# A change to a kernel

A Trainium2 kernel in raw Bass. Each change is traced through the code before it is run; then its result is given, and at the end why.

## The inputs

From the reference program:

~~~python
kernel_name = 'mk_conv_seq_d1_conv_nchw32_0fd8ea'
_drawn_inputs = setup_inputs
def setup_inputs(seed: int = 0):
    np.random.seed(seed)
    _w = jnp.asarray
    def _rec_inputs():
        import jax
        import jax.numpy as jnp
        _gk = jax.random.key(seed)
        x = -7.109e-05 + 0.9999 * jax.random.normal(jax.random.fold_in(_gk, 1), (8, 32, 512, 512), jnp.float32)
        return x
    x = _rec_inputs()
    def _L0_conv_setup():
        import jax, jax.numpy as jnp
        import numpy as np
        from jax import lax
        B, CIN, COUT, H, W, K, KS = (8, 32, 32, 512, 512, 4, 3)
        EPS = 1e-05
        key = jax.random.key(seed)
        ks = jax.random.split(key, 4)
        x = jax.random.normal(ks[0], (B, CIN, H, W), jnp.float32)
        kernels = jax.random.normal(ks[1], (K, COUT, CIN, KS, KS), jnp.float32) * 0.05
        w_att = jax.random.normal(ks[2], (K, CIN), jnp.float32) * 0.1
        b_att = jax.random.normal(ks[3], (K,), jnp.float32) * 0.01
        gamma = jnp.ones((COUT,), jnp.float32)
        beta = jnp.zeros((COUT,), jnp.float32)
        return {'x': x, 'kernels': kernels, 'w_att': w_att, 'b_att': b_att, 'gamma': gamma, 'beta': beta}
    _L0_conv_all = _L0_conv_setup()
    _L0_conv_in = {k: v for k, v in _L0_conv_all.items() if k in ('kernels', 'w_att', 'b_att', 'gamma', 'beta', )}
    del _L0_conv_all
    return {
        "x": x,
        "L0_conv_kernels": _L0_conv_in["kernels"],
        "L0_conv_w_att": _L0_conv_in["w_att"],
        "L0_conv_b_att": _L0_conv_in["b_att"],
        "L0_conv_gamma": _L0_conv_in["gamma"],
        "L0_conv_beta": _L0_conv_in["beta"],
    }
def setup_inputs(seed=0):
    import zlib
    import numpy as np
    out = dict(_drawn_inputs(seed))
    spreads = {'L0_conv_gamma': (1.0, 0.2), 'L0_conv_beta': (0.0, 0.1)}
    factors = {'L0_conv_w_att': 56.985, 'L0_conv_b_att': 4.224}
    for name, (base, spread) in spreads.items():
        noise = np.random.default_rng([zlib.crc32(name.encode()), seed]).standard_normal(out[name].shape)
        drawn = base * np.exp(spread * noise) if base else spread * noise
        out[name] = jnp.asarray(drawn.astype(out[name].dtype))
    for name, factor in factors.items():
        out[name] = (out[name] * factor).astype(out[name].dtype)
    return out
~~~

## The kernel

This version passes the check below. Parts that the changes do not touch are left out, as marked.

~~~python
from contextlib import ExitStack
import concourse.bass as bass
from concourse import mybir
ALU = mybir.AluOpType
ACT = mybir.ActivationFunctionType
AX_X = mybir.AxisListType.X
F32 = mybir.dt.float32
F32R = mybir.dt.float32r
P = 128
EPS = 1e-5
def dynamic_conv_batchnorm_relu(
    nc: bass.Bass,
# ... lines 13 to 19 left out
):
    B, CI, H, W = x.shape
    K, CO, _, KS, _ = kernels.shape
    assert (CI, CO, KS) == (32, 32, 3) and K * CO == P
    TAPS = KS + 1
# ... lines 25 to 35 stand in the diff
    RING_OUT = 3
    RING_IN = 4
    QUAD = 4
    UNITS = CO // QUAD
    ALL_UNITS = B * UNITS
    STRETCH = WIN * X
    UNIT = QUAD * FLAT
    HALVES = 2
    WARM = 16
    assert TILES % 2 == 0 and CI == TILES
    with ExitStack() as ctx:
        def sb(name, shape, dt=F32):
            return ctx.enter_context(nc.sbuf_tensor(name, shape, dt))
        def sem(name):
            return ctx.enter_context(nc.semaphore(name))
        PITCH = TILES * WIN * X + 1024
# ... lines 52 to 88 stand in the diff
        att = sb("att", [P, K])
        stats = sb("stats", [P, CHUNKS, 6])
        triples = sb("triples", [P, B + 1, 3])
        count = sb("count", [P, 1])
# ... lines 93 to 107 left out
        ps = ctx.enter_context(nc.psum_tensor("ps", [P, 8, BANK], F32))
# ... lines 109 to 111 left out
        x_loaded = [sem(f"x_loaded{i}") for i in range(2)]
# ... lines 113 to 115 left out
        half_loaded = {key: sem(f"half_loaded{key[0]}_{key[1]}") for key in early_half}
        out_written = [sem(f"out_written{i}") for i in range(RING_OUT)]
        tail_written = sem("tail_written")
        pool_summed = sem("pool_summed")
        last_summed = sem("last_summed")
        last_half_loaded = sem("last_half_loaded")
        zeros_set = sem("zeros_set")
# ... lines 123 to 128 stand in the diff
        taps_turned = sem("taps_turned")
        w_each_done = sem("w_each_done")
# ... lines 131 to 134 left out
        w_sum_chain = sem("w_sum_chain")
        w_head_ready = sem("w_head_ready")
# ... lines 137 to 147 stand in the diff
        aggr_done = sem("aggr_done")
        fin_chain = sem("fin_chain")
# ... lines 150 to 153 left out
        varsum_ready = sem("varsum_ready")
# ... lines 155 to 160 stand in the diff
            step(b, 0, 0)
            step(b, 1, 1)
            with eng.Fori(1, TILES // 2 - 1) as j:
                step(b, 2 * j, 0)
# ... lines 165 to 174 left out
        def fixed(v):
            return isinstance(v, int)
# ... lines 177 to 189 left out
        def writes_until(slot, n, half=0):
# ... lines 191 to 193 left out
        def _(sp):
            def load_channel(b, c, slot, signal):
                src = x[bass.ds(b, 1), bass.ds(c, 1), :, :].rearrange("b c (p h) w -> (b c p) (h w)", p=P)
                sp.dma_start(arena[:, slot, :], src).then_inc(signal, 16)
# ... lines 198 to 222 stand in the diff
                    load_channel(0, 4 * u + s, s, first_loaded[s])
            def raw_of(n, pieces):
                b, u = n // UNITS, n % UNITS
                i = b // (B // 2)
                src = raws[i][b - i * B // 2, QUAD * G * u:QUAD * G * (u + 1), 0:TILES * STRETCH]
                return src.rearrange("(c q) (t h x) -> c h t q x", c=QUAD, t=TILES, h=pieces)
            def read(n, only=None):
                slot = (n - 1) % RING_IN
                src = raw_of(n, 1)
                for c in range(QUAD) if only is None else [only]:
                    dst = read_tile[slot][c:P:QUAD, :].rearrange("p (q x) -> p q x", q=G)
                    sp.dma_start(dst, src[c, 0, :, :, :]).then_inc(read_loaded[slot], 16)
            def read_whole(n):
                slot = (n - 1) % RING_IN
                src = raw_of(n, 1)[:, 0, :, :, :].rearrange("c t q x -> t c q x")
                sp.dma_start(read_tile[slot].rearrange("p (q x) -> p q x", q=G), src).then_inc(read_loaded[slot], 16)
# ... lines 239 to 255 stand in the diff
                    sp.wait_ge(pool_summed, CI * (b + 1) + c - 1)
                    load_channel(b + 1, c, 2 + s, pool_loaded[s])
            def sample(b, i):
                if fixed(b) and b == B - 1:
# ... lines 260 to 270 left out
            def last_sample(b):
                early = [(0, 0, c) for c in range(QUAD)] + [(n, None, c) for n in (1, 2) for c in range(QUAD)]
                for t in range(TILES):
                    tile(b, t, t % 2, [])
# ... lines 275 to 280 stand in the diff
                        n, half, c = early[t - 2]
                        if half is None:
                            read(n, c)
# ... lines 284 to 290 stand in the diff
            read_half(4, 0)
            sp.wait_ge(pair_done, PAIRS * B * TILES)
            read_half(3, 1)
            read_half(4, 1)
            for i in range(2):
                sp.wait_ge(raw_written[i], 16 * B * TILES // 2)
            for n in range(1 + RING_IN, ALL_UNITS - 1):
                sp.wait_ge(normalised, steps_until(n - RING_IN + 1))
                read_whole(n)
            n = ALL_UNITS - 1
            sp.wait_ge(normalised, steps_until(n - RING_IN + 1))
            src = raw_of(n, HALVES)
            for half in range(HALVES):
                signal = last_half_loaded if half else read_loaded[(n - 1) % RING_IN]
                for c in range(QUAD):
                    dst = read_tile[(n - 1) % RING_IN][c:P:QUAD, :].rearrange("p (q h x) -> p h q x", q=G, h=HALVES)
                    sp.dma_start(dst[:, half, :, :], src[c, half, :, :, :]).then_inc(signal, 16)
            for slot in range(RING_OUT):
                sp.wait_ge(out_written[slot], 16 * writes_until(slot, ALL_UNITS - 2))
            sp.wait_ge(tail_written, 16 * TAIL_WRITES)
# ... lines 311 to 318 stand in the diff
            pool.wait_ge(consts_set, 2)
            nc.gpsimd.affine_select(out=ident[:, :], in_=ident[:, :], compare_op=ALU.not_equal, fill=1.0,
                                    base=0, pattern=[[-1, P]], channel_multiplier=1).then_inc(consts_set, 1)
            for off in range(G):
                pool.wait_ge(same_channel_set, 1 + off)
                nc.gpsimd.affine_select(out=same_channel[:, :, :], in_=same_channel[:, :, :],
# ... lines 325 to 338 stand in the diff
                nc.scalar.activation(arena[:, slot, :], arena[:, slot, :], ACT.Copy,
                                     accum_out=sums[:, bass.ds(c, 1)]).then_inc(pool_summed, 1)
            def sum_next(b, c, s):
                act.wait_ge(pool_loaded[s], 8 * (CI * (b - 1) + c - s) + 16)
                sum_channel(c, 2 + s)
            def exponentials(b):
# ... lines 345 to 366 stand in the diff
                nc.scalar.activation(raw_tile[:, slot, 4 * half:4 * half + 4, :].rearrange("p w c -> p (w c)"),
                                     ps[:, bank:bank + 2, :].rearrange("p a n -> p (a n)"),
                                     ACT.Copy).then_inc(raw_copied, 1)
            def write_raw(b, t, slot, i):
                act.wait_ge(raw_copied, PAIRS * (TILES * b + t) + PAIRS)
                dst = raws[i][bass.ds(b - i * B // 2, 1), :, bass.ds(WIN * X * t, WIN * X)]
                dst = dst.rearrange("b p x -> (b p) x")
                act.dma_start(dst, raw_tile[:, slot, :, :].rearrange("p w x -> p (w x)")).then_inc(raw_written[slot], 16)
            params = [(watt[:, :, :], w_att), (batt[:, :], b_att), (gam[:, :], gamma), (bet[:, :], beta)]
            for c in range(CI):
# ... lines 377 to 379 left out
                if c == 0:
                    act.dma_start(k_raw[:, :, :, :], kernels.rearrange("k o i u v -> (k o) i u v")).then_inc(kernels_loaded, 16)
                if 4 <= c < 4 + len(params):
                    to, of = params[c - 4]
                    act.dma_start(to, of.partition_broadcast(P)).then_inc(params_loaded, 16)
# ... lines 385 to 412 stand in the diff
                    copy_pair(n, 1, slot)
                    write_raw(b, t, slot, i)
            def pool_next(b, t, slot):
                if fixed(b) and b == B - 1:
                    return
                if fixed(t) and t == 0:
# ... lines 419 to 426 stand in the diff
            act.wait_ge(scale_ready, 2)
# ... lines 428 to 434 stand in the diff
                b, u = n // UNITS, n % UNITS
                return out[b, QUAD * u:QUAD * (u + 1), :, :].rearrange("c (t h k r) x -> h k t c (r x)", t=TILES, h=HALVES, k=parts)
            done = 0
            for n in range(ALL_UNITS):
                u = n % UNITS
                slot = (n - 1) % RING_IN
# ... lines 441 to 447 stand in the diff
                            act.wait_ge(read_loaded[slot], 16 * sum(reads_of(m) for m in range(1, n + 1) if (m - 1) % RING_IN == slot))
                        elif n == ALL_UNITS - 1:
                            act.wait_ge(last_half_loaded, 16 * QUAD)
                        if n == ALL_UNITS - 1:
                            act.wait_ge(normalised, steps_until(n))
# ... lines 453 to 459 stand in the diff
                    else:
                        out_slot = (HALVES * n + half) % RING_OUT
                        to = out_half[out_slot]
                        if HALVES * n + half >= RING_OUT:
                            act.wait_ge(out_written[out_slot], 16 * writes_until(out_slot, n, half))
# ... lines 465 to 467 left out
                    dst = rows_of(n, parts)
                    rows = WIN // 2 // parts
                    for k in range(parts):
# ... lines 471 to 478 left out
                        act.dma_start(dst[half, k, :, :, :], to[:, UNIT // 2 // parts * k:UNIT // 2 // parts * (k + 1)]).then_inc(
# ... lines 480 to 510 stand in the diff
                dve.wait_ge(pool_total, b + 1)
                nc.vector.tensor_scalar(pooled[:, :], ps[:, 3, 0:CI], 1.0 / (H * W), None,
                                        ALU.mult).then_inc(pool_total_read, 1)
                dve.wait_ge(pool_total_read, b + 1)
                nc.vector.tensor_tensor(prod[:, :, :], watt[:, :, :],
                                        pooled[:, :].unsqueeze(1).to_broadcast([P, K, CI]),
                                        ALU.mult).then_inc(att_chain, 1)
                dve.wait_ge(att_chain, k0 + 1)
                nc.vector.tensor_reduce(logit[:, :], prod[:, :, :], AX_X, ALU.add).then_inc(att_chain, 1)
                dve.wait_ge(att_chain, k0 + 2)
                nc.vector.tensor_tensor(logit[:, :], logit[:, :], batt[:, :], ALU.add).then_inc(att_chain, 1)
                dve.wait_ge(att_chain, k0 + 3)
                nc.vector.tensor_reduce(small[:, 2:3], logit[:, :], AX_X, ALU.max).then_inc(att_chain, 1)
                dve.wait_ge(att_chain, k0 + 4)
                nc.vector.tensor_scalar(small[:, 0:1], small[:, 2:3], -1.0, None, ALU.mult).then_inc(logits_ready, 1)
            def combine(b):
                k0 = W_SUM_STEPS * b
                dve.wait_ge(exp_ready, b + 1)
                nc.vector.reciprocal(small[:, 3:4], small[:, 1:2]).then_inc(w_sum_chain, 1)
                dve.wait_ge(w_sum_chain, k0 + 1)
                nc.vector.tensor_scalar(att[:, :], expo[:, :], small[:, 3:4], None, ALU.mult).then_inc(w_sum_chain, 1)
                if fixed(b) and b == 0:
                    dve.wait_ge(w_each_done, 1)
                for k in range(K):
                    one = w_each[:, k, :, :, :, :].rearrange("p s o r f -> p (s o r f)")
                    dve.wait_ge(w_sum_chain, k0 + 2 + k)
                    if k == 0:
                        last = nc.vector.tensor_scalar(w_sum[:, :], one, att[:, 0:1], None, ALU.mult)
                    else:
                        last = nc.vector.scalar_tensor_tensor(out=w_sum[:, :], in0=one, scalar=att[:, k:k + 1],
                                                              in1=w_sum[:, :], op0=ALU.mult, op1=ALU.add)
                    last.then_inc(w_sum_chain, 1)
            def split_w_rest(b):
                dve.wait_ge(w_head_ready, b + 1)
                if not fixed(b) or b > 0:
                    dve.wait_ge(pair_done, PAIRS * TILES * b)
# ... lines 547 to 566 stand in the diff
                    last = nc.vector.bn_stats(stats[:, bass.ds(4 * t + 2 * half + a, 1), :].rearrange("p o s -> p (o s)"),
                                              raw_tile[:, slot, 4 * half + 2 * a:4 * half + 2 * a + 2, :]
                                              .rearrange("p w c -> p (w c)"))
                last.then_inc(stats_done, 1)
# ... lines 571 to 587 left out
            for of, to in ((gam, unit_gamma), (bet, unit_beta)):
                for c in range(QUAD):
                    if c == 0:
                        last = nc.vector.tensor_scalar(to[:, :], of[:, 0:CO:QUAD], quarter_of[:, 0:1], None, ALU.mult)
                    else:
                        dve.wait_ge(affine_set, steps)
                        last = nc.vector.scalar_tensor_tensor(out=to[:, :], in0=of[:, c:CO:QUAD], scalar=quarter_of[:, c:c + 1],
                                                              in1=to[:, :], op0=ALU.mult, op1=ALU.add)
                    last.then_inc(affine_set, 1)
                    steps += 1
            dve.wait_ge(same_channel_set, 1 + G)
            nc.vector.tensor_reduce(unit_of[:, :], same_channel[:, :, 0].rearrange("p (u c) -> p u c", c=QUAD), AX_X,
                                    ALU.add).then_inc(affine_set, 1)
            nc.vector.tensor_reduce(row_quarter[:, :], same_channel[:, :, 0].rearrange("p (u c) -> p c u", c=QUAD), AX_X,
                                    ALU.add).then_inc(affine_set, 1)
# ... lines 603 to 639 stand in the diff
            pair_stats(B * TILES - 1, TILES - 1, 1, 1)
            aggregate(B, CHUNKS - 2, CHUNKS, PAIRS * TILES * B)
# ... lines 642 to 648 left out
            dve.wait_ge(affine_set, 2 * QUAD + 3)
# ... lines 650 to 667 left out
            link(nc.vector.tensor_tensor(square, unit_scale[:, :], mean, ALU.mult))
# ... lines 669 to 682 stand in the diff
                first = fixed(b) and b == 0
                last = nc.tensor.matmul(ps[:, 3, 0:CI], ones[:, :], sums[:, :], start=True, stop=not first)
                if first:
# ... lines 686 to 750 stand in the diff
            pe.wait_ge(same_channel_set, 1 + G)
            pe.wait_ge(mean_ready, 1)
            pe.wait_ge(raw_copied, PAIRS * B * TILES)
            sel = same_channel[:, :, :].rearrange("p c g -> p (c g)")
            nc.tensor.matmul(ps[:, 0, 0:1], sel, total[:, 0:1], start=True, stop=True).then_inc(meansum_ready, 1)
# ... lines 756 to 775 left out
~~~

## The check

Each version is built for the chip and then run in the instruction-level simulator with its race detector on. The run must end, and the outputs must be finite and agree with the reference within bounds. A version can fail by a data race, a semaphore race, a deadlock, NaN or inf, wrong values, a read of memory that it has not written, or a refusal by the build. The simulator fills memory that was never written with NaN and refuses most reads of bytes that still belong to an earlier tile. The race detector takes semaphore waits and drains, with what follows from them, as order. Queue order serves between TensorE's matmuls and transposes, except in the row-tile case below; on another engine it does not order a compute instruction's write after an earlier compute instruction's read, whatever the distance. It also counts as data races, when nothing orders them, two engines on one PSUM bank and 32-partition quadrant, reads included; two matmuls from different row tiles of one tiling mode into one bank and quadrant; and two Pool instructions in which different Q7 cores both read or both write the same 16 partitions, the cores being counted from each operand's start partition. A wait on an engine's compute instruction covers its earlier compute instructions. Most reads of SBUF or PSUM bytes last written under another tensor's name are refused, padding included.

## Change 1, to the kernel above

~~~diff
--- before.py
+++ after.py
@@ -25,11 +25,10 @@
     X = W // 2
     WIN = 8
     TILES = H // (2 * WIN)
-    LOADED = WIN // 2 + 1
     PAIRS = 2
     G = P // CI
-    ROW = 2 * (X + 16)
-    ODD = X + 16
+    HALF = P // 2
+    QUARTER_ROWS = WIN // 2
     FLAT = H * W // P
     BANK = 512
     CHUNKS = TILES * 4
@@ -52,37 +51,49 @@
         raws = [nc.dram_tensor(f"raw_conv{i}", [B // 2, P, PITCH], F32, kind="Internal").ap() for i in range(2)]
         arena = sb("arena", [P, 4, FLAT])
         raw_tile = arena[:, 0:2, :].rearrange("p s (w c) -> p s w c", w=WIN)
-        x_tile = sb("x_tile", [P, 2, LOADED, W])
+        x_tile = sb("x_tile", [P, 2, QUARTER_ROWS, W])
+        x_top = sb("x_top", [HALF, W])
+        zeros = x_top[0:CI, :]
+        spread_x = sb("spread_x", [P, 2, WIN, X + 1])
         ahead = sb("ahead", [P, 2, UNIT])
-        head = sb("head", [P, 2, WIN + 1, ROW], F32R)
-        rest = sb("rest", [P, 2, WIN + 1, ROW], F32R)
+        head = sb("head", [P, 2, 2 * WIN + 1, X], F32R)
+        rest = sb("rest", [P, 2, 2 * WIN + 1, X], F32R)
         w_head = sb("w_head", [P, TAPS, P], F32R)
         w_rest = sb("w_rest", [P, TAPS, P], F32R)
-        w_sum = sb("w_sum", [P, TAPS * P])
         w_each = ahead[:, 1, 0:K * TAPS * CO * 4].rearrange("p (k s o r f) -> p k s o r f", k=K, s=TAPS, o=CO, r=2)
+        def by_row(flat):
+            return flat.rearrange("p (r y) -> p r y", r=2)
+        def rows_in(tensor, first, last):
+            return tensor[:, :, first:last, :].rearrange("p r w c -> p r (w c)").bitcast(F32)
         def as_unit(tensor):
-            flat = tensor[:, :, :, :].rearrange("p s w c -> p (s w c)").bitcast(F32)
-            return flat[:, 0:UNIT]
+            return tensor[:, :, :, :].rearrange("p r w c -> p (r w c)").bitcast(F32)[:, X:X + UNIT]
         read_tile = [ahead[:, 0, :], ahead[:, 1, :], as_unit(head), as_unit(rest)]
         flat_x = x_tile[:, :, :, :].rearrange("p s v x -> p (s v x)")
         out_half = [arena[:, 2 * i:2 * i + 2, :].rearrange("p s x -> p (s x)") for i in range(2)]
         out_half += [flat_x[:, 0:UNIT // 2]]
-        early_half = {(0, 0): arena[:, 2:4, :].rearrange("p s x -> p (s x)"), (0, 1): flat_x[:, 0:UNIT // 2]}
+        early_half = {(0, 0): arena[:, 2:4, :], (0, 1): by_row(flat_x)}
         for unit, tensor in ((3, head), (4, rest)):
             for half in range(2):
-                early_half[unit, half] = tensor[:, half, :, :].rearrange("p w c -> p (w c)").bitcast(F32)[:, 0:UNIT // 2]
+                early_half[unit, half] = rows_in(tensor, WIN * half, WIN * (half + 1))
         k_raw = ahead[:, 0, 0:CI * KS * KS].rearrange("p (i u v) -> p i u v", i=CI, u=KS)
-        k_rows = ahead[:, 0, FLAT:FLAT + 2 * KS * P].rearrange("p (r v g i) -> p r v g i", r=2, v=KS, g=G)
-        ident = ahead[:, 0, 2 * FLAT:2 * FLAT + P]
-        ones = sb("ones", [P, P])
+        PADDED = KS + 2
+        k_pad = ahead[:, 0, FLAT:FLAT + PADDED * PADDED * CI].rearrange("p (v u i) -> p v u i", v=PADDED, u=PADDED)
+        k_rows = ahead[:, 0, 3 * FLAT:3 * FLAT + 4 * PADDED * 2 * CI].rearrange("p (n v u i) -> p n v u i", n=4, v=PADDED, u=2)
+        in_ahead = [2 * FLAT]
+        def early_only(size):
+            in_ahead[0] += size
+            return ahead[:, 0, in_ahead[0] - size:in_ahead[0]]
+        ident = early_only(P)
+        ones = early_only(P)
+        w_sum = early_only(TAPS * P)
+        watt = early_only(K * CI).rearrange("p (k i) -> p k i", k=K)
+        prod = early_only(K * CI).rearrange("p (k i) -> p k i", k=K)
+        spread_top = early_only(X + 1)
         same_channel = sb("same_channel", [P, CO, G])
-        zeros = sb("zeros", [CI, W])
         sums = sb("sums", [P, CI])
         last_sum = sb("last_sum", [P, 1])
         pooled = sb("pooled", [P, CI])
-        watt = sb("watt", [P, K, CI])
         batt = sb("batt", [P, K])
-        prod = sb("prod", [P, K, CI])
         logit = sb("logit", [P, K])
         small = sb("small", [P, 4])
         expo = sb("expo", [P, K])
@@ -123,6 +134,7 @@
         consts_set = sem("consts_set")
         same_channel_set = sem("same_channel_set")
         buffers_set = sem("buffers_set")
+        k_pad_set = sem("k_pad_set")
         k_rows_set = sem("k_rows_set")
         quarter_of_set = sem("quarter_of_set")
         affine_set = sem("affine_set")
@@ -137,11 +149,14 @@
         w_rest_ready = sem("w_rest_ready")
         w_head_used = sem("w_head_used")
         att_chain = sem("att_chain")
+        top_loaded = sem("top_loaded")
+        first_spread = sem("first_spread")
+        x_spread = sem("x_spread")
         head_ready = sem("head_ready")
+        rest_unshifted = sem("rest_unshifted")
         rest_ready = sem("rest_ready")
-        odd_head_low_ready = sem("odd_head_low_ready")
-        odd_head_up_ready = sem("odd_head_up_ready")
-        odd_rest_ready = sem("odd_rest_ready")
+        top_ready = sem("top_ready")
+        first_bank_done = sem("first_bank_done")
         pair_done = sem("pair_done")
         raw_copied = sem("raw_copied")
         stats_done = sem("stats_done")
@@ -155,6 +170,7 @@
         sqrt_ready = sem("sqrt_ready")
         scale_ready = sem("scale_ready")
         normalised = sem("normalised")
+        WEIGHT_BLOCKS = [(d, a, ro, fo) for d in range(2) for a in range(2) for ro in range(2) for fo in range(2)]
         ATT_STEPS = 4
         W_SUM_STEPS = 2 + K
         def tiles_of_sample(eng, b, step):
@@ -198,25 +214,27 @@
             for c in range(4):
                 load_channel(0, c, c, first_loaded[c])
             def load_x(b, t, slot):
-                top, bottom = fixed(t) and t == 0, fixed(t) and t == TILES - 1
-                def rows(g, v0, v1):
-                    dst = x_tile[g * CI:(g + 1) * CI, slot, v0:v1, :]
-                    if (top and g == 0 and v0 == 0) or (bottom and g == 1 and v0 == LOADED - 1):
+                bottom = fixed(t) and t == TILES - 1
+                def rows(h, r, v0, v1):
+                    at = h * HALF + r * CI
+                    dst = x_tile[at:at + CI, slot, v0:v1, :]
+                    if bottom and h == 1 and r == 1 and v0 == QUARTER_ROWS - 1:
                         src = zeros[:, :].unsqueeze(1)
                     else:
-                        at = 2 * WIN * t + 4 * v0 - (4 if g == 0 else 0)
-                        src = x[bass.ds(b, 1), :, bass.ds(at, 4 * (v1 - v0)), :]
-                        src = src.rearrange("b c (v o) x -> (b c) v o x", o=4)[:, :, (g - 1) % 4, :]
+                        top_row = 2 * WIN * t + WIN * h + 2 * v0 + 2 * r
+                        src = x[bass.ds(b, 1), :, bass.ds(top_row, 2 * (v1 - v0)), :]
+                        src = src.rearrange("b c (v o) x -> (b c) v o x", o=2)[:, :, 1 - r, :]
                     sp.dma_start(dst, src).then_inc(x_loaded[slot], 16)
-                for v in range(0, LOADED - 1, 2):
-                    for g in (0, 2, 1, 3):
-                        if top and g == 0 and v == 0:
-                            rows(g, 0, 1)
-                            rows(g, 1, 2)
+                if fixed(t) and t == 0:
+                    src = x[bass.ds(b, 1), :, 0:1, :].rearrange("b c v x -> (b c) (v x)")
+                    sp.dma_start(x_top[CI:2 * CI, :], src).then_inc(top_loaded, 16)
+                for v in range(0, QUARTER_ROWS, 2):
+                    for h, r in ((0, 0), (1, 0), (0, 1), (1, 1)):
+                        if bottom and h == 1 and r == 1:
+                            rows(h, r, *((0, 3) if v == 0 else (3, 4)))
                         else:
-                            rows(g, v, v + 2)
-                for g in (0, 1):
-                    rows(g, LOADED - 1, LOADED)
+                            rows(h, r, v, v + 2)
+            load_x(0, 0, 0)
             with sp.Fori(1, CI // 4) as u:
                 for s in range(4):
                     sp.wait_ge(pool_summed, 4 * u + s - 3)
@@ -239,17 +257,20 @@
             def read_half(n, half, only=None):
                 src = raw_of(n, HALVES)
                 for c in range(QUAD) if only is None else [only]:
-                    dst = early_half[n, half][c:P:QUAD, :].rearrange("p (q x) -> p q x", q=G)
-                    sp.dma_start(dst, src[c, half, :, :, :]).then_inc(half_loaded[n, half], 16)
+                    dst = early_half[n, half][c:P:QUAD, :, :].rearrange("p r (f x) -> p r f x", f=2)
+                    for r in range(2):
+                        sp.dma_start(dst[:, r, :, :], src[c, half, :, 2 * r:2 * r + 2, :]).then_inc(half_loaded[n, half], 16)
             def tile(b, t, slot, channels):
                 n = TILES * b + t
                 if fixed(n) and n == 0:
-                    sp.wait_ge(zeros_set, 2)
+                    return
+                if fixed(n) and n == 2:
+                    sp.wait_ge(first_spread, 1)
+                if not fixed(n) or n >= 3:
+                    sp.wait_ge(x_spread, n - 2)
+                load_x(b, t, slot)
                 if fixed(n) and n == 1:
                     sp.wait_ge(last_summed, 1)
-                if not fixed(n) or n >= 2:
-                    sp.wait_ge(rest_ready, n - 1)
-                load_x(b, t, slot)
                 if fixed(b) and b == B - 1:
                     return
                 for c, s in channels:
@@ -275,6 +296,9 @@
                     if t == 2:
                         sp.wait_ge(pool_summed, CI * B)
                         sp.wait_ge(w_sum_chain, W_SUM_STEPS * B)
+                        sp.wait_ge(w_head_ready, B)
+                        sp.wait_ge(w_rest_ready, B)
+                        sp.wait_ge(rest_ready, TILES * (B - 1) + 1)
                         for i in range(2):
                             sp.wait_ge(raw_written[i], 16 * TILES // 2)
                     if 2 <= t < 2 + len(early):
@@ -284,7 +308,7 @@
                         else:
                             read_half(n, half, c)
             all_samples(sp, sample)
-            sp.wait_ge(rest_ready, B * TILES)
+            sp.wait_ge(x_spread, B * TILES - 1)
             read_half(0, 1)
             sp.wait_ge(pair_done, PAIRS * (B * TILES - 1))
             read_half(3, 0)
@@ -311,8 +335,7 @@
         @block.gpsimd
         def _(pool):
             nc.gpsimd.memset(zeros[:, :], 0.0).then_inc(zeros_set, 1)
-            nc.gpsimd.memset(x_tile[2 * CI:P, :, LOADED - 1, :], 0.0).then_inc(zeros_set, 1)
-            pool.wait_ge(zeros_set, 2)
+            pool.wait_ge(zeros_set, 1)
             nc.gpsimd.memset(ones[:, :], 1.0).then_inc(consts_set, 1)
             nc.gpsimd.memset(ident[:, :], 0.0).then_inc(consts_set, 1)
             nc.gpsimd.memset(same_channel[:, :, :], 0.0).then_inc(same_channel_set, 1)
@@ -325,14 +348,15 @@
                                         compare_op=ALU.not_equal, fill=1.0 / G, base=-off,
                                         pattern=[[-G, CO], [0, G]],
                                         channel_multiplier=1).then_inc(same_channel_set, 1)
-        def split_view(t, slot):
-            return t[:, slot, 0:WIN + 1:2, :].rearrange("p w (f c) -> p w f c", f=2)[:, :, :, 0:X]
-        def x_view(slot):
-            return x_tile[:, slot, :, :].rearrange("p w (c f) -> p w f c", f=2)
-        def upper_of_odd(t, slot):
-            return t[2 * CI:P, slot, 1:WIN:2, :], t[0:2 * CI, slot, 2:WIN + 1:2, :].bitcast(F32)
-        def lower_of_odd(t, slot):
-            return t[0:2 * CI, slot, 1:WIN:2, :], t[2 * CI:P, slot, 0:WIN:2, :].bitcast(F32)
+        def column_halves(tile):
+            return tile.rearrange("p v (c f) -> p f v c", f=2)
+        def spread_of(slot, h, f):
+            to = spread_x[f * HALF:(f + 1) * HALF, slot, QUARTER_ROWS * h:QUARTER_ROWS * (h + 1), f:f + X]
+            return to, column_halves(x_tile[h * HALF:(h + 1) * HALF, slot, :, :])[:, f, :, :]
+        def top_spread_of(f):
+            return spread_top[f * HALF:(f + 1) * HALF, f:f + X], x_top[:, :].rearrange("p (c f) -> p f c", f=2)[:, f, :]
+        def x_count(b, t, slot):
+            return TILES // 2 * 128 * b + 64 * (t - slot) + 128
         @block.scalar
         def _(act):
             def sum_channel(c, slot):
@@ -345,22 +369,27 @@
                 act.wait_ge(logits_ready, b + 1)
                 nc.scalar.activation(expo[:, :], logit[:, :], ACT.Exp, bias=small[:, 0:1],
                                      accum_out=small[:, 1:2]).then_inc(exp_ready, 1)
-            def split_head(b, t, slot):
+            def spread_rows(b, t, slot):
+                n = TILES * b + t
+                if not fixed(n) or n >= 2:
+                    act.wait_ge(rest_ready, n - 1)
+                if fixed(t) and t == 0:
+                    act.wait_ge(top_loaded, 16 * b + 16)
+                    for f in range(2):
+                        to, of = top_spread_of(f)
+                        nc.scalar.activation(to, of, ACT.Copy)
                 act.wait_ge(x_loaded[slot], x_count(b, t, slot))
-                nc.scalar.activation(split_view(head, slot), x_view(slot), ACT.Copy).then_inc(head_ready, 1)
-            def x_count(b, t, slot):
-                first = 16 if slot == 0 else 0
-                return (TILES // 2 * 160 + first) * b + 80 * (t - slot) + 160 + first
+                for h in range(2):
+                    for f in range(2):
+                        to, of = spread_of(slot, h, f)
+                        last = nc.scalar.activation(to, of, ACT.Copy)
+                last.then_inc(x_spread, 1)
             def split_w_head(b):
                 act.wait_ge(w_sum_chain, W_SUM_STEPS * (b + 1))
                 if not fixed(b) or b > 0:
                     act.wait_ge(w_head_used, b)
                 nc.scalar.activation(w_head[:, :, :].rearrange("p s m -> p (s m)"), w_sum[:, :],
                                      ACT.Copy).then_inc(w_head_ready, 1)
-            def copy_head(n, slot):
-                act.wait_ge(head_ready, n + 1)
-                to, of = lower_of_odd(head, slot)
-                nc.scalar.activation(to, of, ACT.Copy).then_inc(odd_head_low_ready, 1)
             def copy_pair(n, half, slot):
                 act.wait_ge(pair_done, PAIRS * n + half + 1)
                 bank = 4 * slot + 2 * half
@@ -385,28 +414,33 @@
             nc.scalar.activation(arena[:, 3, 0:FLAT // 2], arena[:, 3, 0:FLAT // 2], ACT.Copy,
                                  accum_out=sums[:, CI - 1:CI]).then_inc(pool_summed, 1)
             exponentials(0)
-            act.wait_ge(zeros_set, 2)
-            split_head(0, 0, 0)
+            act.wait_ge(x_loaded[1], x_count(0, 1, 1))
+            for f in range(2):
+                to, of = spread_of(1, 0, f)
+                nc.scalar.activation(to, of, ACT.Copy)
             split_w_head(0)
-            copy_head(0, 0)
+            for f in range(2):
+                to, of = spread_of(1, 1, f)
+                last = nc.scalar.activation(to, of, ACT.Copy)
+            last.then_inc(x_spread, 1)
             def step(b, t, slot, i):
                 n = TILES * b + t
                 other = 1 - slot
                 if not (fixed(t) and t == 0):
                     copy_pair(n - 1, 1, other)
                     write_raw(b, t - 1, other, i)
-                last = fixed(n) and n == B * TILES - 1
-                if not last:
-                    if fixed(t) and t == TILES - 1:
-                        split_head(b + 1, 0, other)
-                    else:
-                        split_head(b, t + 1, other)
-                    copy_head(n + 1, other)
+                if fixed(t) and t >= TILES - 2:
+                    if not (fixed(b) and b == B - 1):
+                        spread_rows(b + 1, slot, slot)
+                else:
+                    spread_rows(b, t + 2, slot)
                 pool_next(b, t, slot)
                 if not fixed(n) or n >= 2:
                     act.wait_ge(raw_written[slot], 8 * (n - slot))
                     act.wait_ge(stats_done, PAIRS * n - 2)
                 copy_pair(n, 0, slot)
+                if fixed(t) and t == TILES - 2 and not (fixed(b) and b == B - 1):
+                    exponentials(b + 1)
                 if fixed(t) and t == TILES - 1:
                     if not (fixed(b) and b == B - 1):
                         split_w_head(b + 1)
@@ -419,8 +453,6 @@
                     act.wait_ge(pool_total, b + 1)
                 for c, s in pooled_beside(t, slot):
                     sum_next(b + 1, c, s)
-                if fixed(t) and t == TILES - 2:
-                    exponentials(b + 1)
             all_samples(act, lambda b, i: tiles_of_sample(act, b, lambda b, t, slot: step(b, t, slot, i)))
             act.wait_ge(varsum_ready, 1)
             nc.scalar.activation(by_unit[:, 2, :], by_unit[:, 1, :], ACT.Sqrt).then_inc(sqrt_ready, 1)
@@ -428,7 +460,7 @@
             def natural(tensor):
                 return tensor.rearrange("p (w r c f) -> p f r w c", r=2, f=2, c=X)
             def planes(tensor, rows):
-                return tensor.rearrange("p (r f w x) -> p f r w x", r=2, f=2, w=rows)
+                return tensor.rearrange("p r (f w x) -> p f r w x", f=2, w=rows)
             for i in range(2):
                 act.wait_ge(raw_written[i], 16 * B * TILES // 2)
             def rows_of(n, parts):
@@ -441,7 +473,7 @@
                 tail = n - (ALL_UNITS - 2)
                 for half in range(HALVES):
                     if (n, half) in early_half:
-                        act.wait_ge(half_loaded[n, half], 16 * QUAD)
+                        act.wait_ge(half_loaded[n, half], 16 * 2 * QUAD)
                         source = planes(early_half[n, half], WIN // 2)
                     else:
                         if half == 0:
@@ -453,7 +485,7 @@
                             act.dma_start(rows_of(n - 1, 1)[half, 0, :, :, :],
                                           ahead[:, 0, UNIT // 2 * half:UNIT // 2 * (half + 1)]).then_inc(tail_written, 16)
                         rows = slice(WIN // 2 * half, WIN // 2 * (half + 1))
-                        source = planes(read_tile[slot], WIN)[:, :, :, rows, :]
+                        source = planes(by_row(read_tile[slot]), WIN)[:, :, :, rows, :]
                     if tail >= 0:
                         act.wait_ge(normalised, steps_until(n))
                         to = ahead[:, tail, UNIT // 2 * half:UNIT // 2 * (half + 1)]
@@ -480,31 +512,30 @@
                             tail_written if tail >= 0 else out_written[out_slot], 16)
         @block.vector
         def _(dve):
-            for t in (head, rest):
-                pads = t[:, :, :, :].rearrange("p s w (f c) -> p (s w) f c", f=2)[:, :, :, X:]
-                nc.vector.memset(pads.bitcast(F32), 0.0).then_inc(buffers_set, 1)
-            nc.vector.memset(w_each[:, :, :, :, :, :], 0.0).then_inc(buffers_set, 1)
-            nc.vector.memset(k_rows[:, :, :, :, :], 0.0).then_inc(k_rows_set, 1)
+            for of in (spread_x[:, :, :, :].rearrange("p s w c -> p (s w) c"), spread_top.unsqueeze(1)):
+                nc.vector.memset(of[0:HALF, :, X:X + 1], 0.0).then_inc(buffers_set, 1)
+                nc.vector.memset(of[HALF:P, :, 0:1], 0.0).then_inc(buffers_set, 1)
+            nc.vector.memset(k_pad[:, :, :, :], 0.0).then_inc(k_pad_set, 1)
             nc.vector.memset(triples[:, 0:B - 1, :], float(CHUNKS * BANK)).then_inc(buffers_set, 1)
             nc.vector.memset(triples[:, B - 1, :], float((CHUNKS - 2) * BANK)).then_inc(buffers_set, 1)
             nc.vector.memset(triples[:, B, :], float(2 * BANK)).then_inc(buffers_set, 1)
             dve.wait_ge(kernels_loaded, 16)
-            dve.wait_ge(k_rows_set, 1)
-            for ro in range(2):
-                nc.vector.tensor_copy(k_rows[:, ro, :, ro:ro + KS, :],
-                                      k_raw[:, :, :, :].rearrange("p i u v -> p v u i")).then_inc(k_rows_set, 1)
+            dve.wait_ge(k_pad_set, 1)
+            for v in range(KS):
+                nc.vector.tensor_copy(k_pad[:, KS - v, 1:1 + KS, :],
+                                      k_raw[:, :, :, v].rearrange("p i u -> p u i")).then_inc(k_pad_set, 1)
+            dve.wait_ge(k_pad_set, 1 + KS)
+            for u in range(4):
+                nc.vector.tensor_copy(k_rows[:, u, :, :, :], k_pad[:, :, u:u + 2, :]).then_inc(k_rows_set, 1)
             dve.wait_ge(consts_set, 3)
             for c in range(QUAD):
                 nc.vector.tensor_reduce(quarter_of[:, c:c + 1], ident[:, c:P:QUAD], AX_X,
                                         ALU.add).then_inc(quarter_of_set, 1)
             dve.wait_ge(taps_turned, 1)
-            dve.wait_ge(buffers_set, 6)
-            for ro in range(2):
-                for dx in range(KS):
-                    i = ro * KS + dx
-                    turned = ps[:, i // 4, (i % 4) * P:(i % 4 + 1) * P].rearrange("p (k o) -> p k o", k=K)
-                    for f in range(2):
-                        last = nc.vector.tensor_copy(w_each[:, :, dx + f, :, ro, f], turned)
+            dve.wait_ge(buffers_set, 7)
+            for i, (d, a, ro, fo) in enumerate(WEIGHT_BLOCKS):
+                turned = ps[:, i // 4, (i % 4) * P:(i % 4 + 1) * P].rearrange("p (k o) -> p k o", k=K)
+                last = nc.vector.tensor_copy(w_each[:, :, 2 * d + a, :, ro, fo], turned)
             last.then_inc(w_each_done, 1)
             def attention(b):
                 k0 = ATT_STEPS * b
@@ -547,20 +578,46 @@
                 nc.vector.tensor_tensor(w_rest[:, :, :].rearrange("p s m -> p (s m)"), w_sum[:, :],
                                         w_head[:, :, :].rearrange("p s m -> p (s m)").bitcast(F32),
                                         ALU.subtract).then_inc(w_rest_ready, 1)
-            def split_rest(n, slot):
+            def split_top():
+                head_top, rest_top = (t[:, :, 0, :] for t in (head, rest))
+                nc.vector.tensor_copy(head_top[:, 0, :], spread_top[:, 0:X])
+                nc.vector.tensor_copy(head_top[:, 1, :], spread_top[:, 1:X + 1]).then_inc(top_ready, 1)
+                def subtract(b):
+                    dve.wait_ge(top_ready, 3 * b + 1)
+                    for a in range(2):
+                        last = nc.vector.tensor_tensor(rest_top[:, a, :], spread_top[:, a:a + X],
+                                                       head_top[:, a, :].bitcast(F32), ALU.subtract).then_inc(top_ready, 1)
+                return subtract
+            def split_tile(b, t, slot):
+                n = TILES * b + t
+                rows = slice(WIN * slot + 1, WIN * slot + 1 + WIN)
+                first = fixed(t) and t == 0
+                if fixed(n) and n == 0:
+                    dve.wait_ge(first_spread, 1)
+                else:
+                    dve.wait_ge(x_spread, n)
+                if slot == 0 and not (fixed(n) and n == 0):
+                    dve.wait_ge(first_bank_done, n)
+                if slot == 1 and (not fixed(n) or n >= 2):
+                    dve.wait_ge(pair_done, PAIRS * (n - 1))
+                if first:
+                    subtract = split_top()
+                elif slot == 0:
+                    dve.wait_ge(rest_ready, n)
+                    for part in (head, rest):
+                        nc.vector.tensor_copy(part[:, :, 0, :], part[:, :, 2 * WIN, :].bitcast(F32))
+                plain, shifted = (spread_x[:, slot, :, a:a + X] for a in range(2))
+                nc.vector.tensor_copy(head[:, 0, rows, :], plain)
+                nc.vector.tensor_copy(head[:, 1, rows, :], shifted).then_inc(head_ready, 1)
+                if first:
+                    subtract(b)
                 dve.wait_ge(head_ready, n + 1)
-                nc.vector.tensor_tensor(split_view(rest, slot), x_view(slot), split_view(head, slot).bitcast(F32),
-                                        ALU.subtract).then_inc(rest_ready, 1)
-            def copy_odd(n, slot, new_kernel_of=None):
-                to, of = upper_of_odd(head, slot)
-                nc.vector.tensor_copy(to, of).then_inc(odd_head_up_ready, 1)
-                dve.wait_ge(rest_ready, n + 1)
-                to, of = lower_of_odd(rest, slot)
-                nc.vector.tensor_copy(to, of).then_inc(odd_rest_ready, 1)
-                if new_kernel_of is not None:
-                    split_w_rest(new_kernel_of)
-                to, of = upper_of_odd(rest, slot)
-                nc.vector.tensor_copy(to, of).then_inc(odd_rest_ready, 1)
+                nc.vector.tensor_tensor(rest[:, 0, rows, :], plain, head[:, 0, rows, :].bitcast(F32),
+                                        ALU.subtract).then_inc(rest_unshifted, 1)
+                nc.vector.tensor_tensor(rest[:, 1, rows, X - 1:X], shifted[:, :, X - 1:X], head[:, 1, rows, X - 1:X].bitcast(F32),
+                                        ALU.subtract)
+                dve.wait_ge(rest_unshifted, n + 1)
+                nc.vector.tensor_copy(rest[:, 1, rows, 0:X - 1], rest[:, 0, rows, 1:X].bitcast(F32)).then_inc(rest_ready, 1)
             def pair_stats(n, t, half, slot):
                 dve.wait_ge(raw_copied, PAIRS * n + half + 1)
                 for a in range(2):
@@ -603,37 +660,50 @@
             dve.wait_ge(affine_set, steps + 2)
             nc.vector.tensor_scalar(same_quarter[:, :, :], row_quarter[:, :].unsqueeze(1).to_broadcast([P, P // QUAD, QUAD]),
                                     float(G), None, ALU.mult).then_inc(affine_set, 1)
+            dve.wait_ge(zeros_set, 1)
+            dve.wait_ge(top_loaded, 16)
+            for f in range(2):
+                to, of = top_spread_of(f)
+                nc.vector.tensor_copy(to, of)
+            dve.wait_ge(x_loaded[0], x_count(0, 0, 0))
+            for h in range(2):
+                for f in range(2):
+                    to, of = spread_of(0, h, f)
+                    last = nc.vector.tensor_copy(to, of)
+            last.then_inc(first_spread, 1)
+            split_tile(0, 0, 0)
             dve.wait_ge(first_loaded[3], 4 * CI)
             nc.vector.tensor_reduce(last_sum[:, :], arena[:, 3, FLAT // 2:FLAT], AX_X, ALU.add).then_inc(last_summed, 1)
             dve.wait_ge(params_loaded, 16 * 4)
             attention(0)
             combine(0)
-            dve.wait_ge(head_ready, 1)
-            to, of = upper_of_odd(head, 0)
-            nc.vector.tensor_copy(to, of).then_inc(odd_head_up_ready, 1)
             split_w_rest(0)
-            split_rest(0, 0)
-            dve.wait_ge(rest_ready, 1)
-            for to, of in (lower_of_odd(rest, 0), upper_of_odd(rest, 0)):
-                nc.vector.tensor_copy(to, of).then_inc(odd_rest_ready, 1)
-            def step(b, t, slot):
+            def statistics(b, t, slot):
                 n = TILES * b + t
                 other = 1 - slot
-                last_sample = fixed(b) and b == B - 1
-                final = fixed(t) and t == TILES - 1
-                makes_kernel = fixed(t) and t == TILES - 2 and not last_sample
-                if makes_kernel:
-                    attention(b + 1)
-                if not (final and last_sample):
-                    split_rest(n + 1, other)
-                    copy_odd(n + 1, other, b + 1 if final else None)
-                if makes_kernel:
-                    combine(b + 1)
                 if not (fixed(t) and t == 0):
                     tile_stats(n - 1, t - 1, other)
                 elif not (fixed(b) and b == 0):
                     tile_stats(n - 1, TILES - 1, other)
                     aggregate(b - 1, 0, CHUNKS, PAIRS * TILES * b)
+            def step(b, t, slot):
+                other = 1 - slot
+                last_sample = fixed(b) and b == B - 1
+                final = fixed(t) and t == TILES - 1
+                if final:
+                    if not last_sample:
+                        split_tile(b + 1, 0, other)
+                        split_w_rest(b + 1)
+                    statistics(b, t, slot)
+                elif slot == 1:
+                    statistics(b, t, slot)
+                    split_tile(b, t + 1, other)
+                else:
+                    split_tile(b, t + 1, other)
+                    if fixed(t) and t == TILES - 2 and not last_sample:
+                        attention(b + 1)
+                        combine(b + 1)
+                    statistics(b, t, slot)
             all_samples(dve, lambda b, i: tiles_of_sample(dve, b, step))
             pair_stats(B * TILES - 1, TILES - 1, 0, 1)
             aggregate(B - 1, 0, CHUNKS - 2, PAIRS * TILES * B - 1)
@@ -669,14 +739,12 @@
             nc.vector.tensor_tensor(unit_shift[:, :], unit_beta[:, :], square, ALU.subtract).then_inc(scale_ready, 1)
         @block.tensor
         def _(pe):
-            pe.wait_ge(k_rows_set, 3)
+            pe.wait_ge(k_rows_set, 4)
             pe.wait_ge(consts_set, 3)
-            for ro in range(2):
-                for dx in range(KS):
-                    i = ro * KS + dx
-                    rows = k_rows[:, ro, dx, :, :].rearrange("p g i -> p (g i)")
-                    last = nc.tensor.matmul(ps[:, i // 4, (i % 4) * P:(i % 4 + 1) * P], rows, ident[:, :],
-                                            start=True, stop=True)
+            for i, (d, a, ro, fo) in enumerate(WEIGHT_BLOCKS):
+                v, u = (2 + fo, fo)[a], 2 * d - ro + 1
+                last = nc.tensor.matmul(ps[:, i // 4, (i % 4) * P:(i % 4 + 1) * P], k_rows[:, u, v:v + 2, :, :].rearrange("p v u i -> p (v u i)"),
+                                        ident[:, :], start=True, stop=True)
             last.then_inc(taps_turned, 1)
             def total_pool(b):
                 pe.wait_ge(pool_summed, CI * (b + 1))
@@ -686,65 +754,37 @@
                     pe.wait_ge(last_summed, 1)
                     last = nc.tensor.matmul(ps[:, 3, CI - 1:CI], ones[:, :], last_sum[:, :], start=False, stop=True)
                 last.then_inc(pool_total, 1)
+            pe.wait_ge(w_each_done, 1)
             total_pool(0)
             for _ in range(WARM):
                 nc.tensor.matmul(ps[:, 7, 0:P], ones[:, :], ident[:, :], start=True, stop=True)
-            def first_tile():
-                pe.wait_ge(w_head_ready, 1)
-                pe.wait_ge(head_ready, 1)
-                for odd in range(2):
-                    if odd:
-                        pe.wait_ge(odd_head_low_ready, 1)
-                        pe.wait_ge(odd_head_up_ready, 1)
-                    for bank in range(4):
-                        for s in range(TAPS):
-                            at = (ODD - 1, 0, ODD, 1)[s]
-                            nc.tensor.matmul(ps[:, bank, X * odd:X * (odd + 1)], w_head[:, s, :],
-                                             head[:, 0, 2 * bank + odd, at:at + X], start=(odd == 0 and s == 0), stop=False)
-                for i, (w, part) in ((1, (w_rest, head)), (2, (w_head, rest))):
-                    if i == 1:
-                        pe.wait_ge(w_rest_ready, 1)
-                    if i == 2:
-                        pe.wait_ge(odd_rest_ready, 2)
-                    for bank in range(4):
-                        for s in range(TAPS):
-                            at = (ODD - 1, 0, ODD, 1)[s]
-                            last = nc.tensor.matmul(ps[:, bank, :], w[:, s, :], part[:, 0, 2 * bank:2 * bank + 2, at:at + X],
-                                                    start=False, stop=(i == 2 and s == TAPS - 1))
-                        if i == 2 and bank % 2:
-                            last.then_inc(pair_done, 1)
             def step(b, t, slot):
                 n = TILES * b + t
-                if fixed(n) and n == 0:
-                    first_tile()
-                    return
                 if not fixed(n) or n >= 2:
                     pe.wait_ge(raw_copied, PAIRS * n - 2)
                 if fixed(t) and t == 0:
                     pe.wait_ge(w_head_ready, b + 1)
                 pools = fixed(t) and t == TILES - 2 and not (fixed(b) and b == B - 1)
-                pe.wait_ge(odd_head_low_ready, n + 1)
-                pe.wait_ge(odd_head_up_ready, n + 1)
+                pe.wait_ge(head_ready, n + 1)
                 for bank in range(4):
                     if bank == 1 and pools:
                         total_pool(b + 1)
                     if bank == 3 and pools:
                         pe.wait_ge(pool_total_read, b + 2)
-                    products = ((w_head, head), (w_rest, head), (w_head, rest))
-                    if bank > 0:
-                        products = ((w_head, head), (w_head, rest), (w_rest, head))
-                    for i, (w, part) in enumerate(products):
-                        if i == 1 and bank == 0 and fixed(t) and t == 0:
+                    for i, (w, part) in enumerate(((w_head, head), (w_head, rest), (w_rest, head))):
+                        if i == 1 and bank == 0:
+                            pe.wait_ge(rest_ready, n + 1)
+                        if i == 2 and bank == 0 and fixed(t) and t == 0:
                             pe.wait_ge(w_rest_ready, b + 1)
-                        if i == 2 and bank == 0:
-                            pe.wait_ge(odd_rest_ready, 2 * n + 2)
                         for s in range(TAPS):
-                            at = (ODD - 1, 0, ODD, 1)[s]
+                            row = WIN * slot + 2 * bank + s // 2
                             last = nc.tensor.matmul(ps[:, 4 * slot + bank, :], w[:, s, :],
-                                                    part[:, slot, 2 * bank:2 * bank + 2, at:at + X],
+                                                    part[:, s % 2, row:row + 2, :].rearrange("p w c -> p (w c)"),
                                                     start=(i == 0 and s == 0), stop=(i == 2 and s == TAPS - 1))
                         if i == 1 and bank == 3 and fixed(t) and t == TILES - 1:
                             last.then_inc(w_head_used, 1)
+                    if bank == 0:
+                        last.then_inc(first_bank_done, 1)
                     if bank % 2:
                         last.then_inc(pair_done, 1)
             all_samples(pe, lambda b, i: tiles_of_sample(pe, b, step))
~~~

### Trace

1. The hunks, in order.
- Constants: LOADED, ROW, ODD go; HALF=64 and QUARTER_ROWS=4 arrive.
- Buffers: x_tile shrinks; x_top (holding `zeros`), spread_x and new head/rest [P,2,17,256] appear; k_pad, k_rows, ident, ones, w_sum, watt, prod and spread_top lie in `ahead[:,0]`.
- Semaphores: k_pad_set, top_loaded, first_spread, x_spread, rest_unshifted, top_ready, first_bank_done in; odd_* out.
- SP: load_x rewritten, `load_x(0, 0, 0)` hoisted, `tile` returns at n=0, read_half makes two DMAs per channel, new waits at t=2 of the last sample.
- Pool: one zeros memset.
- ACT: spread_rows runs two tiles ahead; exponentials move behind copy_pair.
- DVE: k_pad/k_rows, 16 blocks into w_each, split_top, split_tile, new step order.
- PE: 16 blocks in banks 0-3, first_tile removed, 2-row windows.

2. Space. Before: arena 32768, x_tile 20480, ahead 65536, head+rest 78336, w_head+w_rest 4096, w_sum 2048, ones 512, zeros 2048, watt 512, prod 512 = 206848. After: 32768 + 16384 + 2048 + 16448 + 65536 + 69632 + 4096 = 206912. Growth is 64 bytes. The small tensors printed, mostly stats at 3072, come to about 4 KiB, against about 6080 bytes below 208 KiB; some small ones are in left-out lines. No overflow appears.

3. Places in `ahead[:,0]`. k_raw is 0..287, k_pad 2048..2847 and early_only 4096 + 128+128+512+128+128+257 = 5377. k_rows spans 6144..7423, below UNIT 8192. No overlap. as_unit ends at 256+8192=8448 ≤ 8704.

4. Weights. A pair d, row r is image row 2m-1+2d+r, so kernel row is 2d+r-ro and padded index 2d-ro+1+r, matching `u = 2 * d - ro + 1`. For a=0, f=0 holds column 2j and f=1 holds 2j-1; k_pad stores column v at 3-v, giving starts 2+fo; a=1 gives fo. Both match `(2 + fo, fo)[a]`. The largest slice is 3:5 of 5. The 16 blocks write every w_each element, so its removed memset is not missed. k_pad_set is 1+3 and k_rows_set 4; buffers_set is 4+3=7, as waited. Is bank 3 used by total_pool while DVE reads it? `pe.wait_ge(w_each_done, 1)` stands before.

5. Loads. r=0 brings rows 16t+8h+1,3,5,7 and r=1 rows 2,4,6,8. At the bottom (0,3) reads rows 16t+10,12,14 and (3,4) zeros. Eight DMAs make 128 per tile; x_count(0,1,1)=128 and x_count(0,2,0)=256 agree.

6. Is `zeros` ordered before SP's bottom read, now that SP's zeros_set wait is gone? DVE waits zeros_set before first_spread, and SP at n=1 waits `last_summed`, a later DVE instruction. That carries the order.

7. At n=2, t is a constant in SP's sample code, so `fixed(n) and n == 2` is true and the wait is `first_spread >= 1`. Does load_x(0,2,0) overwrite x_tile slot 0 under DVE's first spread? last_summed is incremented by a tensor_reduce issued after those copies and after split_tile(0,0,0). A wait on an engine's compute instruction covers its earlier compute instructions, so the n=1 wait protects it.

8. spread_x reuse. Tile n waits `rest_ready >= n-1`, meaning tile n-2 is split. x_spread equals n after tile n, which is what split_tile and SP's n-2 use. spread_top and x_top for b+1 fall under the same waits; top_loaded is 16b+16. Pads are DVE-written and buffers_set 7 was waited.

9. head/rest rows. Slot 0 reads rows 0..8, slot 1 rows 8..16. An even tile n rewrites 0..8 after first_bank_done n; only tile n-1's bank 0 touches row 8, so this suffices. An odd tile rewrites 9..16 after pair_done 2(n-1), the end of tile n-2. The copy of row 16 to row 0 waits `rest_ready >= n`. Could the next odd tile's write of row 16 pass that copy's read on DVE? `dve.wait_ge(head_ready, n + 1)` waits for a later DVE instruction, covering it.

10. rest. The shifted plane is plain one column on; the copy of 0:255 waits rest_unshifted n+1 and column 255 is subtracted separately. rest_ready follows both. top_ready makes 3 per sample: wait 3b+1 fits. The matmul window is 2x256=512 columns, one bank. The tensor_tensor inputs start at partition 0 together, so the Trainium skill's quadrant hang does not arise.

11. Cycles, middle trip n odd. DVE takes stats of n-1 (ACT copies both halves by step n), then split n+1 waits PE bank 0 of tile n, which needs head split in DVE step n-1 and raw_copied 2n-2. ACT's spread of n+2 needs rest_ready n+1, made in DVE step n-1, and SP's load needs x_spread n. All are earlier.

12. t=30. ACT does copy_pair(30,0) after PE bank 1, then exponentials. DVE does split 31, attention (pool_total), combine (exp_ready). PE bank 3 needs only pool_total_read. No loop. At t=31, split_w_head waits w_head_used after bank 3's second product; the third uses w_rest only. Sound.

13. Does the early return at n=0 drop channel loads, or does ACT's two-tile lead meet SP's `pool_summed` waits in a cycle? The channel lists lie in left-out lines 177-189 and 260-270. If SP starts at tile 1 with two channels and then loads one per tile, SP's wait at tile t+1 needs only channel t-1, summed in ACT step t-1. The n=1 last_summed wait fits such a start. It stays unproved.

14. Tail. w_sum_chain, w_head_ready, w_rest_ready and rest_ready 225 cover `ahead[:,0]`; ones is covered through pool_total and combine. read_half(3,0) fills rows 0..7 after pair_done 510, while tile 255 reads rows 8..16. Rows 8..15 wait for 512. q=2r+f fits planes, and 16*2*QUAD counts eight DMAs.

15. Weighing. No printed line fails. The riskiest new access is the reload of x_tile slot 0 at n=2, closed by SP's `last_summed` wait; the remaining doubt is a deadlock through the unseen channel lists. The forecast is a pass.

Verdict before the run: it passes the check (chance of passing: 73 in 100).

### Result

The version passed the check. It also gave the right result on a Trainium2 chip.

## Why change 1 passed

A near version failed with a data race:

~~~text
RaceCondition: Single-core race (core 0)
WRITE(arena) without proper synchronization with prior op READ(arena) which is DVE instruction #62, but this WRITE is only synchronized with DVE instructions through #0. The current op is SDMA packets on HWDGE queue of SP (qSPDynamicHW) engines 0,1,2,3,4,5,6,7,8,9,10,11,12,13,14,15 (#50 on engine 0).
Prior Instruction I-3690 : DVE TensorReduce wait:S[first_loaded3]>=128 out=[dt.float32@last_sum_set:[[1, 128], [1, 1]]] in=[dt.float32@arena_set+7168:[[8192, 128], [1, 1024]]] op=AluOpType.add axis=AxisListType.X  update:S[last_summed]++1
[cut]
~~~

From that version to this one:

~~~diff
--- before.py
+++ after.py
@@ -270,4 +270,6 @@
                     sp.wait_ge(x_spread, n - 2)
                 load_x(b, t, slot)
+                if fixed(n) and n == 1:
+                    sp.wait_ge(last_summed, 1)
                 if fixed(b) and b == B - 1:
                     return
@@ -753,4 +755,5 @@
                     last = nc.tensor.matmul(ps[:, 3, CI - 1:CI], ones[:, :], last_sum[:, :], start=False, stop=True)
                 last.then_inc(pool_total, 1)
+            pe.wait_ge(w_each_done, 1)
             total_pool(0)
             for _ in range(WARM):
~~~

The easiest break was SP's reload of arena slot 3 for sample 1. The last channel of sample 0 is summed in two halves: ACT takes the first, and DVE reduces `arena[:, 3, FLAT // 2:FLAT]` into `last_sum`.

SP's wait before `load_channel(b + 1, c, 2 + s, pool_loaded[s])` is on `pool_summed`, which only ACT increments. It says nothing about DVE's half. `sp.wait_ge(last_summed, 1)` at n = 1, before the channel loop, supplies that order. The kernel before the change had this wait too, ahead of `load_x`; now it follows `load_x`.

The near version lacks it. Its message names an SP DMA writing arena against the DVE TensorReduce on `arena_set+7168`. 3·2048 + 1024 = 7168, exactly that half of slot 3. SP was synchronized with DVE only "through #0". The writer is likely the first load into slot 3; the message does not give its channel.

The rule comes from the code and the message: the reload needs an order after both readers of the buffer. The same wait also covers DVE's first spread of x_tile slot 0 and Pool's memset of `zeros`, since DVE issues that reduce after the copies and after its `zeros_set` wait.

The trace in hindsight. The forecast was right. Steps 6 and 7 both rest on `last_summed` at n = 1, the line that the near run shows to be needed. They used it for `zeros` and for x_tile slot 0. The arena reload, which the message names, was never traced against DVE's half-channel reduce; step 13 came closest with "The n=1 last_summed wait fits such a start". Step 13 rested on left-out channel lists. The pass settles step 13's deadlock doubt and step 2's unlisted small tensors, for this build.

To carry over. When one buffer's contents are reduced in parts by two engines, check that waits, with what follows from them, order the DMA reloading it after both readers. When such a wait is moved or dropped, list every other buffer whose reuse leans on it.
